# A change to a kernel

A Trainium2 kernel in raw Bass. Each change is traced through the code before it is run; then its result is given, and at the end why.

## The inputs

From the reference program:

~~~python
kernel_name = 'mk_adj_resnorm_d4_adj_r2_2a14a9'
~~~

The reference program's inputs, by name, type and shape:

~~~text
x: float32 [16, 512, 64]
adj: float32 [16, 512, 512]
nodemask: bool [16, 512]
L0_gnn_W1: float32 [64, 128]
L0_gnn_b1: float32 [128]
L0_gnn_W2: float32 [128, 64]
L0_gnn_b2: float32 [64]
L1_gnn_kernel: float32 [64, 64]
L2_gnn_gamma: float32 [64]
L2_gnn_beta: float32 [64]
L2_gnn_W: float32 [64, 64]
L2_gnn_b: float32 [64]
L3_gnn_W1: float32 [64, 64]
L3_gnn_b1: float32 [64]
L3_gnn_W2: float32 [64, 64]
L3_gnn_b2: float32 [64]
L3_gnn_W_ih: float32 [192, 64]
L3_gnn_b_ih: float32 [192]
L3_gnn_W_hh: float32 [192, 64]
L3_gnn_b_hh: float32 [192]
~~~

## The kernel

This version passes the check below. Parts that the changes do not touch are left out, as marked.

~~~python
from contextlib import ExitStack
import concourse.bass as bass
from concourse import mybir
ALU = mybir.AluOpType
ACT = mybir.ActivationFunctionType
DT = mybir.dt
F32, F16, BF16, U16, I16, I32, U8 = DT.float32, DT.float16, DT.bfloat16, DT.uint16, DT.int16, DT.int32, DT.uint8
B, N, C, H = 16, 512, 64, 128
P = 128
NT = N // P
PAIRS = B // 2
G = 16
SPAN = N // G
WORD = 16
NH = N // WORD
K = 6
TRIM, KEEP = 10, 2
QW = (0.25, 0.5, 0.25)
EPS = 1e-5
SLOTS = 4
CW = 8
GROUPS = C // 8
STEEP = 64.0
TAUS = 3
MASKS = NT - 1
FIRST, TAG = 0x7F80, 0x7C
DEEP = 4
HOT = 3
BEFORE, PER_STEP = 10, 7
UNITS = K * GROUPS
TURNS = K + K // 2
def comparators(n):
    p = n // 2
    while p:
        q, r, d = n // 2, 0, p
        while True:
            yield p, r, d
            if q == p:
                break
            d, q, r = q - p, q // 2, p
        p //= 2
def sides(t, p, r, d):
    m = sum(1 for i in range(r, N, 2 * p) if i + p + d <= N)
    low = t[:, :, 0:2 * p * m].rearrange("q a (m t w) -> q a m t w", t=2, w=p)[:, :, :, r // p, :]
    if r:
        high = t[:, :, r + d:r + d + 2 * p * m].rearrange("q a (m t w) -> q a m t w", t=2, w=p)[:, :, :, 0, :]
    else:
        high = t[:, :, 0:2 * p * m].rearrange("q a (m t w) -> q a m t w", t=2, w=p)[:, :, :, 1, :]
    return low, high, m
def staying(t, p, d):
    m = (d + p) // (2 * p)
    blocks = t.rearrange("q a (m t w) -> q a m t w", t=2, w=p)
    return blocks[:, :, 0:m, 0, :], blocks[:, :, N // (2 * p) - m:, 1, :]
def wait(eng, sem, value):
    if not isinstance(value, int) or value > 0:
        eng.wait_ge(sem, value)
def hold(eng, sem, value, passed):
    eng.wait_ge(sem, value)
    eng.sem_inc(passed, 1)
def half(g, h):
    return [(q, g * SLOTS + q, g) for q in range(h * SLOTS // 2, (h + 1) * SLOTS // 2)]
def build(nc, x_in, adj_in, mask_in, w0a, b0a, w0b, b0b, k1, gamma, beta, w2, b2,
          w3a, b3a, w3b, b3b, w_ih, b_ih, w_hh, b_hh, out):
    ctx = ExitStack()
    with ctx:
        def sb(name, shape, dt):
            return ctx.enter_context(nc.sbuf_tensor(name, shape, dt))
        def sem(name):
            return ctx.enter_context(nc.semaphore(name))
        parts_d = nc.dram_tensor("parts_d", [3, B, C, N], BF16, kind="Internal").ap()
        adjt_d = nc.dram_tensor("adjt_d", [B, P, NT, N], BF16, kind="Internal").ap()
# ... lines 72 to 94 left out
        with ExitStack() as bank_ctx:
            ring = [bank_ctx.enter_context(nc.psum_tensor(f"ring{i}", [P, 512], F32)) for i in range(2)]
            bcast = bank_ctx.enter_context(nc.psum_tensor("bcast", [P, 3, 512], F32))
            rows = [bank_ctx.enter_context(nc.psum_tensor(f"rows{i}", [P, 512], F32)) for i in range(2)]
            found_bank = bank_ctx.enter_context(nc.psum_tensor("found_bank", [P, 512], F32))
        nb_sum = nv_sum = ring[1][:, 0:NT]
        bank = [ctx.enter_context(nc.psum_tensor(f"bank{i}", [P, 2, 512], F32)) for i in range(SLOTS)]
        sort_ctx = ExitStack()
        with sort_ctx:
            def ss(name, shape, dt):
                return sort_ctx.enter_context(nc.sbuf_tensor(name, shape, dt))
# ... lines 106 to 123 left out
        def sb(name, shape, dt):
            return first_ctx.enter_context(nc.sbuf_tensor(name, shape, dt))
        upper = sb("upper", [P, N], BF16)
        group_id = sb("group_id", [P, G, C], F16)
        first_tag = sb("first_tag", [P, G, C], BF16)
        group_tag = sb("group_tag", [P, G, C], U16)
        one_u = sb("one_u", [P, C], U16)
        sel_a = sb("sel_a", [P, C * 32], F16)
        eq_bias = sb("eq_bias", [P, 1], F32)
        sel_b = sb("sel_b", [P, P * 16], BF16)
        iota_p = sb("iota_p", [P, 1], I32)
        iota_m = sb("iota_m", [P, 2], I32)
        iota_a = sb("iota_a", [P, 1], F32)
        iota_b = sb("iota_b", [P, 1], F32)
        sum16 = sb("sum16", [P, 8], F32)
        sum_to = sb("sum_to", [P, GROUPS, C], F32)
        ones_b = sb("ones_b", [P, 1], BF16)
        below = sb("below", [P, 2, TAUS, G * C], BF16)
        table = sb("table", [P, 3, 2 * GROUPS, C], BF16)
# ... lines 143 to 167 left out
        own = words[:, 0, :].bitcast(BF16).rearrange("p (g c) -> p g c", g=G)
        picked = sb("picked", [P, 4, TAUS, G * C], U16)
        result = sb("result", [P, 4, NT, TAUS, C], U16)
        pool12 = picked[:, :, :, :].rearrange("p w k n -> p (w k n)")
        idx_at = 9 * NT * TAUS * C
        idx = pool12[:, idx_at:idx_at + 2 * NT * K * C].bitcast(F16).rearrange("p (t k d c) -> p t k d c", t=NT, k=K, d=2)
        idx_b = pool12[:, idx_at + 2 * NT * K * C:idx_at + 3 * NT * K * C].bitcast(BF16).rearrange("p (t n) -> p t n", t=NT)
        idx_t = sb("idx_t", [P, K, N], F16)
        idx_bt = sb("idx_bt", [P, 3, N], BF16)
        near = sb("near", [P, DEEP, N], BF16)
        hot = sb("hot", [P, HOT, 2, N], BF16)
        prod = sb("prod", [P, DEEP, N], F32)
        x_now = sb("x_now", [P, NT, C], F32)
        agg = sb("agg", [P, NT, C], F32)
        hid_t = sb("hid_t", [P, N], F32)
        sum_t = sb("sum_t", [P, N], F32)
        feat_t = sum_t[0:C, :]
        pre = sb("pre", [P, NT, C], F32)
        scaled = sb("scaled", [P, NT, C], F32)
# ... lines 187 to 191 left out
        sb = outer
        def slots(name, shape, dt):
            return [sb(f"{name}{i}", shape, dt) for i in range(SLOTS)]
# ... lines 195 to 209 left out
        bn_mom = sb("bn_mom", [C, 2], F32)
        bn_s = sb("bn_s", [C, 4], F32)
        w2f_s = sb("w2f_s", [C + 1, C], F32)
        root = sb("root", [P, B, NT], F32)
        inv_root = sb("inv_root", [P, B, NT], F32)
        last_mom = sb("last_mom", [P, 2, B, NT], F32)
        last_dev = sb("last_dev", [P, B, NT], F32)
        names = """x_loaded w_loaded const cdone xT_ps xT_ev step_done stay_done swap_ready swap_used parts_ready
            parts_out rank_ready rankT_ps rankT_ev mask_ready mT_ps adj_loaded adjb_ready adjT_ps adjT_ev adj_out
            neighT_ready nb_ps middle_ready apart_ready cnt_ps drop_ready rs_ps kept_ready nv_ps nv_read member_ready cw_ps cw_ev
            tile_read limit_ready mask_made mask_used idx_ready idxT_ps idxT_ev table_in adjl_in bc_ps place_ps
            near_ready hot_ready row_ps prod_ready found_ps x_copied nb_read sum_ps sum_ev x1T_ps x1T_ev h_ps h_ev y_ps z_ready
            sd_ready x1_ready tr_ps split_ready g_ps dve_chain out_done sp_passed pe_passed w23_ready wT_ps
            l1_done bT_ps bn_read bn_var bn_dev bn_shift b2f_ps w2f_ready roots2 cur_ready xt_ps xt_ev lin_ps
            cut_ready agg_ps var_ready dev_ready x3_ready ht_ps ht_ev m1_ps m1_ev m2_ps cut2_ready msg_ps msg_ev
            gate_ps rz_ready cand_ready new_ready graph_done last_var last_dev_ready tile_done""".split()
        S = {n: sem(n) for n in names}
        adjs_in = [sem(f"adjs_in{q}") for q in range(SLOTS)]
        block = ctx.enter_context(nc.Block())
        flat = "p a b -> p (a b)"
        nb, en, f1, f2, s1, s2 = (small[:, n, :] for n in range(6))
        def xb(b):
            return x_all[:, :, b, :]
        @block.sync
        def _(sp):
            for t in range(0, NT, 2):
                sp.dma_start(x_all[:, t], x_in.rearrange("b (t p) c -> t p b c", p=P)[t]).then_inc(S["x_loaded"], 16)
            for dst, src in ((w0a_s[0:C, :], w0a), (w0a_s[C:2 * C, :], w0a), (b0a_s[:, :], b0a.rearrange("(h o) -> h o", o=1)), (w0b_s[:, :], w0b),
                             (b0b_s[:, :], b0b.rearrange("(o c) -> o c", o=1)), (k1_s[:, :], k1), (mask_u[:, :], mask_in),
# ... lines 239 to 245 left out
                             (whh_s[C:C + 1, :], b_hh.rearrange("(o c) -> o c", o=1))):
                sp.dma_start(dst, src).then_inc(S["w_loaded"], 16)
            for s in range(3):
                sp.wait_ge(S["parts_ready"], s + 1)
                for h in range(2):
                    sp.dma_start(parts_d[s].rearrange("(a h) c n -> h c a n", h=2)[h], parts[C * h:C * h + C, s]).then_inc(S["parts_out"], 16)
            def load_adj(b):
                sp.dma_start(adj_f[:, :, :], adj_in[b].rearrange("(t p) n -> p t n", p=P)).then_inc(S["adj_loaded"], 16)
            sp.wait_ge(S["parts_out"], 96)
            load_adj(0)
            def body(b, look, d):
                if look is not None:
                    if not (isinstance(look, int) and look == 0):
                        hold(sp, S["row_ps"], look * UNITS, S["sp_passed"])
                    for q in range(4):
                        for s in range(3):
                            sp.dma_start(table[32 * q:32 * q + 32, s, :, 16 * q:16 * q + 16],
                                         parts_d[s, look].rearrange("(g q) (a e) -> q a g e", q=4, e=16)[q]).then_inc(S["table_in"], 16)
                if b is not None:
                    hold(sp, S["adjT_ev"], NT * b + NT, S["sp_passed"])
                    sp.dma_start(adjt_d[b], adj_t[:, :, :]).then_inc(S["adj_out"], 16)
                if d is not None:
                    if not (isinstance(d, int) and d == 0):
                        hold(sp, S["g_ps"], d * NT, S["sp_passed"])
                    hold(sp, S["adj_out"], 16 * d + 16, S["sp_passed"])
                    sp.dma_start(adj_l[:, :, :], adjt_d[d]).then_inc(S["adjl_in"], 16)
                if b is not None and not (isinstance(b, int) and b == B - 1):
                    hold(sp, S["mask_used"], NT * b + NT, S["sp_passed"])
                    load_adj(b + 1)
            body(0, None, None)
            sp.wait_ge(S["cdone"], 2)
            body(1, 0, None)
            with sp.Fori(2, B - 1) as b:
                body(b, b - 1, b - 2)
            body(B - 1, B - 2, B - 3)
            body(None, B - 1, B - 2)
            body(None, None, B - 1)
            sp.wait_ge(S["l1_done"], 1)
            with sp.Fori(0, B // SLOTS) as g0:
                b0 = g0 * SLOTS
                for q in range(SLOTS):
                    b = b0 + q
                    hold(sp, S["graph_done"], b + 1, S["sp_passed"])
                    sp.dma_start(adj_s[q][:, :, :], adjt_d[b]).then_inc(adjs_in[q], 16)
            for t in range(NT):
                sp.wait_ge(S["tile_done"], t + 1)
                sp.dma_start(out.rearrange("b (t p) c -> t p b c", p=P)[t], x_all[:, t]).then_inc(S["out_done"], 16)
            sp.wait_ge(S["out_done"], 64)
        @block.gpsimd
        def _(g):
            n = [0]
            def made(ins):
                ins.then_inc(S["const"], 1)
                n[0] += 1
            def here():
                g.wait_ge(S["const"], n[0])
# ... lines 302 to 312 left out
            here()
            g.drain().then_inc(S["cdone"], 1)
            g.wait_ge(S["parts_out"], 96)
            made(g.iota(iota_p[:, :], [[1, 1]], base=0, channel_multiplier=1))
            made(g.memset(upper[:, :], 1.0))
            sel_a2 = table[:, 0:2, :, :].bitcast(F16).rearrange("p s g c -> p (s g c)")
            made(g.iota(sel_a2, [[0, C], [1, 32]], base=-16, channel_multiplier=0, allow_small_or_imprecise_dtypes=True))
            made(g.memset(sel_a[:, :], 1.0))
            made(g.memset(sum_to[:, :, :], 0.0))
            made(g.memset(sel_b[:, :], 1.0))
            made(g.memset(sum16[:, :], 1.0))
            made(g.memset(ones_b[:, :], 1.0))
            made(g.memset(below[:, :, :, (G - 1) * C:], 1.0))
            made(g.memset(one_u[:, :], 1.0))
            made(g.memset(first_at[:, (G - 1) * C:], 0.0))
            made(g.iota(group_id[:, :, :], [[1, G], [0, C]], base=0, channel_multiplier=0, allow_small_or_imprecise_dtypes=True))
            made(g.iota(group_tag[:, :, :], [[1024, G], [0, C]], base=0, channel_multiplier=0, allow_small_or_imprecise_dtypes=True))
            here()
            made(g.affine_select(out=upper[:, :], in_=upper[:, :], compare_op=ALU.is_ge, fill=0.0, base=0,
                                 pattern=[[1, N]], channel_multiplier=-1))
            made(g.affine_select(out=sel_a2, in_=sel_a2, compare_op=ALU.is_ge, fill=0.0, base=0,
                                 pattern=[[1, C * 32]], channel_multiplier=-32))
            made(g.affine_select(out=sel_a[:, :], in_=sel_a[:, :], compare_op=ALU.is_ge, fill=0.0, base=C * 32,
                                 pattern=[[1, C * 32]], channel_multiplier=-32))
            made(g.affine_select(out=sel_b[:, :], in_=sel_b[:, :], compare_op=ALU.is_ge, fill=0.0, base=0,
                                 pattern=[[1, P * 16]], channel_multiplier=-16))
            made(g.affine_select(out=sum16[:, :], in_=sum16[:, :], compare_op=ALU.is_ge, fill=0.0, base=0,
                                 pattern=[[-16, 8]], channel_multiplier=1))
            here()
            made(g.affine_select(out=sel_a2, in_=sel_a2, compare_op=ALU.is_ge, fill=0.0, base=31,
                                 pattern=[[-1, C * 32]], channel_multiplier=32))
            made(g.affine_select(out=sel_a[:, :], in_=sel_a[:, :], compare_op=ALU.is_ge, fill=0.0, base=31 - C * 32,
                                 pattern=[[-1, C * 32]], channel_multiplier=32))
            made(g.affine_select(out=sel_b[:, :], in_=sel_b[:, :], compare_op=ALU.is_ge, fill=0.0, base=15,
                                 pattern=[[-1, P * 16]], channel_multiplier=16))
            made(g.affine_select(out=sum16[:, :], in_=sum16[:, :], compare_op=ALU.is_ge, fill=0.0, base=15,
                                 pattern=[[16, 8]], channel_multiplier=-1))
            here()
            made(g.tensor_tensor(sel_a[:, :], sel_a[:, :], sel_a2, ALU.add))
            for g8 in range(GROUPS):
                made(g.tensor_copy(sum_to[:, g8, 8 * g8:8 * g8 + 8], sum16[:, :]))
            here()
            made(g.memset(table[:, :, :, :], 0.0))
            here()
            g.drain().then_inc(S["cdone"], 1)
        @block.tensor
        def _(pe):
# ... lines 360 to 379 left out
            def turn_adj(b):
                for j in range(NT):
                    for i in range(NT):
                        if j == 0:
                            pe.wait_ge(S["adjb_ready"], NT * b + i + 1)
                        if i == 0 and j >= 2:
                            pe.wait_ge(S["adjT_ev"], NT * b + j - 1)
                        ins = tp(bcast[:, j % 2, :].bitcast(BF16)[:, P * i:P * i + P], adj_b[:, i, P * j:P * j + P], identb[:, :])
                    ins.then_inc(S["adjT_ps"], 1)
            issued = [0]
            def units(l, n):
                while l is not None and issued[0] < n:
                    u = issued[0]
                    if u + 2 < UNITS:
                        spread(l, u + 2)
                    lookup(l, u)
                    if u % 2 and u >= 3:
                        total(l, u - 3)
                        total(l, u - 2)
                    issued[0] += 1
            def graph(b, l):
                pe.wait_ge(S["neighT_ready"], b + 1)
                for i in range(NT):
                    for j in range(NT):
                        ins = mm(nb_sum[:, i:i + 1], neigh_t[:, j, P * i:P * i + P], ones_b[:, :], start=(j == 0), stop=(j == NT - 1))
                ins.then_inc(S["nb_ps"], 1)
                for i in range(NT):
                    pe.wait_ge(S["adjT_ev"], NT * b + NT)
                    if i == 1:
                        pe.wait_ge(S["nb_read"], b + 1)
                    if i >= 2:
                        pe.wait_ge(S["apart_ready"], NT * b + i - 1)
                    for j in range(NT):
                        ins = mm(ring[i % 2][:, P * j:N], neigh_t[:, j, P * i:P * i + P], upper[:, 0:N - P * j], start=(j == 0), stop=(j == NT - 1))
                    ins.then_inc(S["cnt_ps"], 1)
                    units(l, i + 1)
                units(l, NT + 1)
                for j in range(NT):
                    pe.wait_ge(S["apart_ready"], NT * b + NT)
                    pe.wait_ge(S["drop_ready"], NT * b + NT)
                    if j >= 2:
                        pe.wait_ge(S["kept_ready"], NT * b + j - 1)
                    mm(ring[j % 2][:, :], identb[:, :], drop1[:, j, :], start=True, stop=False)
                    for i in range(NT):
                        ins = mm(ring[j % 2][:, P * i:P * i + P], drop1[:, i, P * j:P * j + P], identb[:, :], start=False, stop=(i == NT - 1))
                    ins.then_inc(S["rs_ps"], 1)
                    units(l, NT + 2 + j)
                pe.wait_ge(S["kept_ready"], NT * b + NT)
                for i in range(NT):
                    for j in range(NT):
                        ins = mm(nv_sum[:, i:i + 1], kept_t[:, j, P * i:P * i + P], ones_b[:, :], start=(j == 0), stop=(j == NT - 1))
                ins.then_inc(S["nv_ps"], 1)
                units(l, BEFORE)
                pe.wait_ge(S["member_ready"], NT * b + NT)
            def chunk(b, i, n):
                u = CW * i + n
                if u >= 2:
                    pe.wait_ge(S["cw_ev"], NT * CW * b + u - 1)
                for j in range(NT):
                    ins = mm(ring[u % 2][:, :], kept_t[:, j, P * i:P * i + P], member[:, j, n // 2, 512 * (n % 2):512 * (n % 2) + 512],
                             start=(j == 0), stop=(j == NT - 1))
                ins.then_inc(S["cw_ps"], 1)
            def spread(l, u):
                k, g8 = divmod(u, GROUPS)
                at, row = 32 * 8 * g8, (k % 2) * C + 8 * g8
                if u:
                    pe.wait_ge(S["near_ready"], UNITS * l + u)
                elif not (isinstance(l, int) and l == 0):
                    pe.wait_ge(S["near_ready"], UNITS * l)
                mm(bcast[:, 2, :], sel_b[:, 16 * row:16 * row + P], idx_bt[:, k // 2, :], start=True, stop=True).then_inc(S["place_ps"], 1)
                if u:
                    pe.wait_ge(S["hot_ready"], UNITS * l + u)
                mm(bcast[:, 0, :], sel_a[:, at:at + P], idx_t[:, k, :], start=True, stop=True)
                mm(bcast[:, 1, :], sel_a[:, at + P:at + 2 * P], idx_t[:, k, :], start=True, stop=True).then_inc(S["bc_ps"], 1)
            def lookup(l, u):
                k, g8 = divmod(u, GROUPS)
                if u == 0:
                    pe.wait_ge(S["table_in"], 192 * l + 192)
                pe.wait_ge(S["hot_ready"], UNITS * l + u + 1)
                if u >= 2:
                    pe.wait_ge(S["prod_ready"], UNITS * l + u - 1)
                for h in range(2):
                    for s in range(3):
                        ins = mm(rows[u % 2][C * h:C * h + C, :], table[:, s, 2 * g8 + h, :], hot[:, u % HOT, h, :], start=(s == 0), stop=(s == 2))
                ins.then_inc(S["row_ps"], 1)
            def total(l, u):
                g8, h = u % GROUPS, u % 2
                if u == 0 and not (isinstance(l, int) and l == 0):
                    pe.wait_ge(S["sum_ev"], l)
                pe.wait_ge(S["prod_ready"], UNITS * l + u + 1)
                mm(found_bank[C * h:C * h + C, :], sum_to[:, g8, :], prod[:, u % DEEP, :], start=(u < 2), stop=(u == UNITS - 1),
                   skip_group_check=True).then_inc(S["found_ps"], 1)
            def gather(l):
                hold(pe, S["x_copied"], l + 1, S["pe_passed"])
                for i in range(NT):
                    ins = mm(found_bank[0:C, P * i:P * i + P], x_now[:, i, :], ident[:, :], start=False, stop=(i == NT - 1), skip_group_check=True)
                ins.then_inc(S["sum_ps"], 1)
            def dense_first(d):
                pe.wait_ge(S["sum_ev"], d + 1)
                mm(ring[1][:, :], w0a_s[:, :], sum_t[:, :], start=True, stop=True).then_inc(S["h_ps"], 1)
            def dense_second(d):
                pe.wait_ge(S["h_ev"], d + 1)
                for i in range(NT):
                    mm(ring[0][:, C * i:C * i + C], hid_t[:, P * i:P * i + P], w0b_s[:, :], start=True, stop=False)
                    ins = mm(ring[0][:, C * i:C * i + C], ones_row[:, :], b0b_s[:, :], start=False, stop=True)
                ins.then_inc(S["y_ps"], 1)
            def dense_turn(d):
                hold(pe, S["x1_ready"], d + 1, S["pe_passed"])
                for i in range(NT):
                    ins = tp(ring[1][0:C, P * i:P * i + P], pre[:, i, :], ident[:, :])
                ins.then_inc(S["x1T_ps"], 1)
            def dense_third(d):
                pe.wait_ge(S["x1T_ev"], d + 1)
                for i in range(NT):
                    ins = mm(ring[0][:, C * i:C * i + C], feat_t[:, P * i:P * i + P], k1_s[:, :], start=True, stop=True)
                ins.then_inc(S["tr_ps"], 1)
            def dense_last(d):
                pe.wait_ge(S["split_ready"], d + 1)
                pe.wait_ge(S["adjl_in"], 16 * d + 16)
                for i in range(NT):
                    for j in range(NT):
                        for s in range(3):
                            ins = mm(ring[1][:, C * i:C * i + C], adj_l[:, j, P * i:P * i + P], split3[:, s, j, :],
                                     start=(j == 0 and s == 0), stop=(j == NT - 1 and s == 2))
                    ins.then_inc(S["g_ps"], 1)
            def turn_idx(b):
                pe.wait_ge(S["idx_ready"], b + 1)
                for u in range(TURNS):
                    if u >= 2:
                        pe.wait_ge(S["idxT_ev"], TURNS * b + u - 1)
                    for i in range(NT):
                        if u < K:
                            ins = tp(bcast[:, u % 2, :].bitcast(F16)[:, P * i:P * i + P], idx[:, i, u, :, :].rearrange(flat), identh[:, :])
                        else:
                            ins = tp(bcast[:, u % 2, :].bitcast(BF16)[:, P * i:P * i + P], idx_b[:, i, P * (u - K):P * (u - K) + P], identb[:, :])
                    ins.then_inc(S["idxT_ps"], 1)
                pe.wait_ge(S["idxT_ev"], TURNS * b + TURNS)
            def body(b, l, d, more=True):
                issued[0] = 0
                if l is not None:
                    spread(l, 0)
                    spread(l, 1)
                if b is not None:
                    graph(b, l)
                    for n in range(CW):
                        if n == 1:
                            pe.wait_ge(S["nv_read"], b + 1)
                        chunk(b, 0, n)
                        if n in (1, 3, 5):
                            units(l, BEFORE + (n + 1) // 2)
                    for i in range(NT):
                        for s in range(PER_STEP):
                            if i + 1 < NT:
                                chunk(b, i + 1, s)
                            units(l, BEFORE + PER_STEP * i + s + 1)
                        if i + 1 < NT:
                            chunk(b, i + 1, CW - 1)
                    pe.wait_ge(S["cw_ev"], NT * CW * b + NT * CW)
                at = BEFORE + PER_STEP * NT
                units(l, at)
                if d is not None:
                    dense_first(d)
                units(l, at + 2)
                if d is not None:
                    dense_second(d)
                units(l, at + 4)
                if d is not None:
                    dense_turn(d)
                units(l, at + 5)
                if d is not None:
                    dense_third(d)
                units(l, at + 7)
                if d is not None:
                    dense_last(d)
                units(l, UNITS)
                if l is not None:
                    total(l, UNITS - 2)
                    total(l, UNITS - 1)
                    gather(l)
                if b is not None:
                    if more:
                        turn_adj(b + 1)
                        pe.wait_ge(S["adjT_ev"], NT * b + 2 * NT)
                    turn_idx(b)
# ... lines 564 to 585 left out
            def turn(q, k, src):
                for i in range(NT):
                    ins = tp(bank[q][0:C, k, P * i:P * i + P], src[:, i, :], ident[:, :])
                return ins
# ... lines 590 to 639 left out
        def _(act):
# ... lines 641 to 668 left out
            def convert(b):
                act.wait_ge(S["adj_loaded"], 16 * b + 16)
                if not (isinstance(b, int) and b == 0):
                    act.wait_ge(S["rs_ps"], NT * b)
                else:
                    act.wait_ge(S["parts_out"], 96)
                for i in range(NT):
                    run(adj_b[:, i, :], adj_f[:, i, :], ACT.Copy, accum_out=rowsum[:, b, i:i + 1]).then_inc(S["adjb_ready"], 1)
            def keep_turned(b):
                if not (isinstance(b, int) and b == 0):
                    act.wait_ge(S["cw_ps"], NT * CW * b)
                for j in range(NT):
                    act.wait_ge(S["adjT_ps"], NT * b + j + 1)
                    run(neigh_t[:, j, :], bcast[:, j % 2, :].bitcast(BF16)[:, 0:N], ACT.Copy)
                    run(adj_t[:, j, :], bcast[:, j % 2, :].bitcast(BF16)[:, 0:N], ACT.Copy).then_inc(S["adjT_ev"], 1)
            def apart_from(b, i):
                if i == 0:
                    act.wait_ge(S["middle_ready"], b + 1)
                act.wait_ge(S["cnt_ps"], NT * b + i + 1)
                wait(act, S["drop_ready"], NT * b + i - 1)
                run(apart_of[:, i % 2, :], ring[i % 2][:, :], ACT.Abs, bias=s1[:, i:i + 1]).then_inc(S["apart_ready"], 1)
            def chunk(b, i, n):
                u = CW * i + n
                if n == 0:
                    wait(act, S["tile_read"], NT * b + i - 1)
                    wait(act, S["mask_made"], MASKS * b + (i - 1 if i < 2 else i - 2))
                if n == 2:
                    wait(act, S["tile_read"], NT * b + i)
                act.wait_ge(S["cw_ps"], NT * CW * b + u + 1)
                at = slice(512 * (n % 2), 512 * (n % 2) + 512)
                dst = cnt2[:, i % 2, at] if n < 2 else words[:, n // 2, at] if n < 6 else first[:, at]
                run(dst, ring[u % 2][:, :], ACT.Copy).then_inc(S["cw_ev"], 1)
            def mask(b, i, k):
                if k == 0:
                    act.wait_ge(S["limit_ready"], b + 1)
                    act.wait_ge(S["cw_ev"], NT * CW * b + CW * i + 2)
                    wait(act, S["mask_used"], NT * b + i - 1)
                ins = run(below[:, i % 2, k, 0:(G - 1) * C], cnt2[:, i % 2, 0:(G - 1) * C], ACT.Sigmoid,
                          bias=edge[:, i, k:k + 1], scale=-STEEP)
                if k == 2:
                    ins.then_inc(S["mask_made"], 1)
            spread_to = [0]
            def units(l, n):
                while l is not None and spread_to[0] < min(n, UNITS):
                    spread(l, spread_to[0])
                    spread_to[0] += 1
            def spread(l, u):
                act.wait_ge(S["place_ps"], UNITS * l + u + 1)
                if u >= DEEP:
                    act.wait_ge(S["prod_ready"], UNITS * l + u - DEEP + 1)
                run(near[:, u % DEEP], bcast[:, 2, :], ACT.Copy).then_inc(S["near_ready"], 1)
                act.wait_ge(S["bc_ps"], UNITS * l + u + 1)
                if u >= HOT:
                    act.wait_ge(S["row_ps"], UNITS * l + u - HOT + 1)
                run(hot[:, u % HOT].rearrange(flat), bcast[:, 0:2, :].rearrange(flat), ACT.Relu, bias=eq_bias[:, :]).then_inc(S["hot_ready"], 1)
            def hidden(d):
                act.wait_ge(S["h_ps"], d + 1)
                run(hid_t[:, :], ring[1][:, :], ACT.Relu, bias=b0a_s[:, :]).then_inc(S["h_ev"], 1)
            def root_of(d, n):
                act.wait_ge(S["z_ready"], 3 * d + n + 1)
                run(inv[:, n % 2, :], small[:, 13 if n == 1 else 14, :], ACT.Sqrt).then_inc(S["sd_ready"], 1)
            def feature(d):
                act.wait_ge(S["x1T_ps"], d + 1)
                run(feat_t[:, :], ring[1][0:C, :], ACT.Copy).then_inc(S["x1T_ev"], 1)
            def keep_sum(l, d):
                act.wait_ge(S["sum_ps"], l + 1)
                if d is not None:
                    act.wait_ge(S["tr_ps"], d + 1)
                run(sum_t[:, :], found_bank[:, :], ACT.Copy).then_inc(S["sum_ev"], 1)
            def body(b, l, d, more=True):
                spread_to[0] = 0
                if l is not None:
                    run(x_now[:, :, :], xb(l), ACT.Copy).then_inc(S["x_copied"], 1)
                units(l, 2)
                if b is not None:
                    for i in range(NT):
                        apart_from(b, i)
                        units(l, i + 3)
                    units(l, BEFORE + 2)
                    for n in range(CW):
                        chunk(b, 0, n)
                        if n in (1, 3, 5):
                            units(l, BEFORE + 2 + (n + 1) // 2)
                    for i in range(NT):
                        for s in range(PER_STEP):
                            if i + 1 < NT:
                                chunk(b, i + 1, s)
                                if s in (3, 4, 5):
                                    mask(b, i + 1, s - 3)
                            units(l, BEFORE + 2 + PER_STEP * i + s + 1)
                        if i + 1 < NT:
                            chunk(b, i + 1, CW - 1)
                at = BEFORE + PER_STEP * NT + 2
                units(l, at)
                if d is not None:
                    hidden(d)
                units(l, at + 2)
                if d is not None:
                    root_of(d, 0)
                units(l, at + 4)
                if d is not None:
                    root_of(d, 1)
                    feature(d)
                units(l, at + 6)
                if b is not None and more:
                    convert(b + 1)
                units(l, UNITS)
                if d is not None:
                    root_of(d, 2)
                if l is not None:
                    keep_sum(l, d)
                if b is not None:
                    if more:
                        keep_turned(b + 1)
                    for u in range(TURNS):
                        act.wait_ge(S["idxT_ps"], TURNS * b + u + 1)
                        run(idx_t[:, u, :] if u < K else idx_bt[:, u - K, :], bcast[:, u % 2, :].bitcast(F16 if u < K else BF16)[:, 0:N], ACT.Copy).then_inc(S["idxT_ev"], 1)
# ... lines 786 to 831 left out
        def _(dve):
# ... lines 833 to 835 left out
            def did(ins):
                ins.then_inc(S["dve_chain"], 1)
                count[0] += 1
                return count[0]
            def need(n):
                if n > 0:
                    dve.wait_ge(S["dve_chain"], n)
            def then(ins):
                need(did(ins))
            def restart():
                need(count[0])
                dve.sem_clear(S["dve_chain"])
                count[0] = 0
            def tell(name):
                need(count[0])
                v.engine_nop().then_inc(S[name], 1)
            dve.wait_ge(S["cdone"], 1)
            dve.wait_ge(S["xT_ev"], PAIRS)
            def apart(t, m, p):
                return t.rearrange("q (a m w) -> q a m w", a=PAIRS, w=p)
# ... lines 856 to 901 left out
            def rank_bits(b):
                then(v.tensor_copy(rank_u[:, 0], rank_t[:, :, b, :]))
                did(ts(rank_u[:, 1], rank_u[:, 0], SPAN - 1, None, ALU.bitwise_and))
                then(ts(rank_u[:, 2], rank_u[:, 0], 5, None, ALU.logical_shift_right))
                did(v.tensor_copy(group_of[:, :, :], rank_u[:, 2]))
                did(ts(shares[:, 2].bitcast(U16), rank_u[:, 1], -256.0, 16384.0, ALU.mult, ALU.add))
                did(ts(rank_u[:, 0], rank_u[:, 0], WORD - 1, None, ALU.bitwise_and))
                then(ts(rank_u[:, 1], rank_u[:, 1], 4, None, ALU.logical_shift_right))
                then(tt(rank_u[:, 2], one_u[:, :].unsqueeze(1).to_broadcast([P, NT, C]), rank_u[:, 0], ALU.logical_shift_left))
                then(tt(shares[:, 1], rank_u[:, 2], rank_u[:, 1], ALU.mult))
                then(tt(shares[:, 0], rank_u[:, 2], shares[:, 1], ALU.subtract))
# ... lines 913 to 925 left out
            def graph(b, l):
# ... lines 927 to 933 left out
                members(b, 2)
                dve.wait_ge(S["nb_ps"], b + 1)
                did(ts(en, nb_sum, float(TRIM), None, ALU.is_gt))
                then(ts(small_u[:, 0, :], nb_sum, 1.0, None, ALU.add))
# ... lines 938 to 946 left out
                for i in range(NT):
                    dve.wait_ge(S["apart_ready"], NT * b + i + 1)
                    stt(out=drop1[:, i, :], in0=apart_of[:, i % 2, :], scalar=s2[:, i:i + 1], in1=adj_b[:, i, :], op0=ALU.is_equal, op1=ALU.mult).then_inc(S["drop_ready"], 1)
                    units(l, i + 1)
                members(b, 3)
                units(l, NT + 1)
                for j in range(NT):
                    dve.wait_ge(S["rs_ps"], NT * b + j + 1)
                    then(stt(out=kept_t[:, j, :], in0=ring[j % 2][:, :], scalar=0.0, in1=neigh_t[:, j, :], op0=ALU.is_equal, op1=ALU.mult))
                    tt(kept_t[:, j, P * j:P * j + P], kept_t[:, j, P * j:P * j + P], identb[:, :], ALU.add).then_inc(S["kept_ready"], 1)
                    units(l, NT + 2 + j)
                dve.wait_ge(S["nv_ps"], b + 1)
                for t in range(3):
                    did(ts(mult3[:, :, t], nv_sum, float(t + 1), -float(t + 1), ALU.mult, ALU.add))
# ... lines 961 to 965 left out
                ts(edge[:, :, :], limit[:, :, :], 0.5, STEEP, ALU.add, ALU.mult).then_inc(S["limit_ready"], 1)
                for t in range(3):
                    did(ts(weight[:, :, t, 1], frac3[:, :, t], QW[t] / 4, None, ALU.mult))
                units(l, BEFORE)
                need(count[0])
                for t in range(3):
                    did(ts(weight[:, :, t, 0], weight[:, :, t, 1], -1.0, QW[t], ALU.mult, ALU.add))
                need(count[0])
            def value(l, u):
                dve.wait_ge(S["row_ps"], UNITS * l + u + 1)
                if u >= DEEP:
                    dve.wait_ge(S["found_ps"], UNITS * l + u - DEEP + 1)
                stt(out=prod[:, u % DEEP, :], in0=near[:, u % DEEP, :], scalar=iota_b[:, :], in1=rows[u % 2][:, :], op0=ALU.is_equal, op1=ALU.mult).then_inc(S["prod_ready"], 1)
            valued = [0]
            def units(l, n):
                while l is not None and valued[0] < n:
                    value(l, valued[0])
                    valued[0] += 1
            def select(b, i, l):
                at, cnt = BEFORE + PER_STEP * i, cnt2[:, i % 2]
                dve.wait_ge(S["cw_ev"], NT * CW * b + CW * i + 2)
                last, starts = (G - 1) * C, picked[:, 3].bitcast(BF16)
                need(count[0])
# ... lines 989 to 995 left out
                units(l, at + 1)
                dve.wait_ge(S["cw_ev"], NT * CW * b + CW * i + 6)
                need(count[0])
                if i == 0:
# ... lines 1000 to 1002 left out
                units(l, at + 2)
                dve.wait_ge(S["cw_ev"], NT * CW * b + CW * i + CW)
                ts(first[:, :].bitcast(U16), first[:, :].bitcast(U16), FIRST, None, ALU.bitwise_and).then_inc(S["dve_chain"], 1)
                count[0] += 1
# ... lines 1007 to 1015 left out
                dve.wait_ge(S["tile_read"], NT * b + i + 1)
                tt(starts, starts, first_at[:, :].unsqueeze(1).to_broadcast([P, TAUS, G * C]), ALU.mult).then_inc(S["mask_used"], 1)
                units(l, at + 5)
                need(count[0])
# ... lines 1020 to 1028 left out
            def r3(n):
                return result[:, n].rearrange("p t k c -> p (t k c)")
            tmp = [pool12[:, big * n:big * n + big] for n in range(9)]
            q3 = "p (q c) -> p q c"
            def rows_of(t):
                return t.rearrange(q3, c=C)
            def coarse(s):
                return idx[:, :, :, 0, :].rearrange("p t (q s) c -> p t q s c", s=2)[:, :, :, s, :].rearrange("p t q c -> p (t q) c")
            def fine(s):
                return idx_b[:, :, :].rearrange("p t (q s c) -> p t q s c", s=2, c=C)[:, :, :, s, :].rearrange("p t q c -> p (t q) c")
            def pop(word, x2, x4, x8, t):
                then(ts(t, word, 1, 0x5555, ALU.logical_shift_right, ALU.bitwise_and))
                then(tt(x2, word, t, ALU.subtract))
                did(ts(t, x2, 2, 0x3333, ALU.logical_shift_right, ALU.bitwise_and))
                then(ts(x4, x2, 0x3333, None, ALU.bitwise_and))
                then(tt(x4, x4, t, ALU.add))
                then(ts(t, x4, 4, None, ALU.logical_shift_right))
                then(tt(t, t, x4, ALU.add))
                then(ts(x8, t, 0x0F0F, None, ALU.bitwise_and))
# ... lines 1048 to 1051 left out
            def bits_start():
                then(ts(t, cx, 1023, None, ALU.bitwise_and))
                lim = limit[:, :, :].rearrange("p i t -> p (i t)").unsqueeze(2).to_broadcast([P, NT * TAUS, C])
                then(tt(rows_of(r), lim, rows_of(t), ALU.subtract))
# ... lines 1056 to 1074 left out
            def bits_second():
                then(ts(t, x8, 255, None, ALU.bitwise_and))
                then(tt(bit, r, t, ALU.is_ge))
                did(tt(t, t, bit, ALU.mult))
                then(ts(sh, bit, 3, None, ALU.logical_shift_left))
                then(tt(r, r, t, ALU.subtract))
# ... lines 1081 to 1125 left out
            def norm_a():
                for i in range(NT):
                    did(v.bn_stats(stats[:, i, :], pre[:, i, :]))
                need(count[0])
                for i in range(NT):
                    did(v.bn_aggr(moments[:, i, :], stats[:, i, :]))
                need(count[0])
                then(ts(small[:, 14, :], moments[:, :, 1], EPS, None, ALU.add))
                tell("z_ready")
            def norm_b():
                then(v.reciprocal(inv[:, 0, :], inv[:, 0, :]))
                for i in range(NT):
                    did(ts(pre[:, i, :], pre[:, i, :], moments[:, i, 0:1], inv[:, 0, i:i + 1], ALU.subtract, ALU.mult))
                need(count[0])
            def ffn_end(l):
                dve.wait_ge(S["y_ps"], l + 1)
                for i in range(NT):
                    did(stt(out=pre[:, i, :], in0=ring[0][:, C * i:C * i + C], scalar=mask_t[:, i, bass.ds(l, 1)], in1=x_all[:, i, l, :], op0=ALU.mult, op1=ALU.add))
                need(count[0])
                norm_a()
            def gcn_start(l):
                dve.wait_ge(S["sd_ready"], 3 * l + 1)
                norm_b()
                tell("x1_ready")
                then(ts(small[:, 12, :], rowsum[:, l, :], 1.0, None, ALU.add))
                did(ts(small[:, 11, :], small[:, 12, :], 0.0, None, ALU.is_gt))
                then(ts(small[:, 13, :], small[:, 12, :], 1e-30, None, ALU.max))
                tell("z_ready")
                dve.wait_ge(S["sd_ready"], 3 * l + 2)
                then(v.reciprocal(inv[:, 1, :], inv[:, 1, :]))
                then(tt(inv[:, 1, :], inv[:, 1, :], small[:, 11, :], ALU.mult))
            def gcn_middle(l):
                dve.wait_ge(S["tr_ps"], l + 1)
                product = ring[0][:, 0:NT * C].rearrange("p (t c) -> p t c", t=NT)
                then(tt(scaled[:, :, :], product, inv[:, 1, :].unsqueeze(2).to_broadcast([P, NT, C]), ALU.mult))
                split()
                tell("split_ready")
            def split():
                then(v.tensor_copy(split3[:, 0], scaled[:, :, :]))
                then(tt(agg[:, :, :], scaled[:, :, :], split3[:, 0], ALU.subtract))
                then(v.tensor_copy(split3[:, 1], agg[:, :, :]))
                then(tt(split3[:, 2], agg[:, :, :], split3[:, 1], ALU.subtract))
            def gcn_end(l):
                dve.wait_ge(S["g_ps"], NT * l + NT)
                then(tt(scaled[:, :, :].rearrange(flat), ring[1][:, 0:NT * C], scaled[:, :, :].rearrange(flat), ALU.add))
                for i in range(NT):
                    did(ts(scaled[:, i, :], scaled[:, i, :], inv[:, 1, i:i + 1], 0.0, ALU.mult, ALU.max))
                need(count[0])
                then(tt(pre[:, :, :], pre[:, :, :], scaled[:, :, :], ALU.add))
                norm_a()
            def gcn_done(l):
                dve.wait_ge(S["sd_ready"], 3 * l + 3)
                norm_b()
                then(v.tensor_copy(xb(l), pre[:, :, :]))
            def body(b, l, d):
                valued[0] = 0
                if b is not None:
                    graph(b, l)
                    for i in range(NT):
                        select(b, i, l)
                at = BEFORE + PER_STEP * NT
                units(l, at)
                need(count[0]) if count[0] else None
                if b is not None:
                    bits_start()
                units(l, at + 1)
                if b is not None:
                    bits_first(l, at)
                units(l, at + 2)
                if d is not None:
                    ffn_end(d)
                units(l, at + 3)
                if b is not None:
                    pop(wl, x2, x4, x8, t)
                units(l, at + 4)
                if d is not None:
                    gcn_start(d)
                units(l, at + 5)
                if b is not None:
                    bits_second()
                units(l, at + 6)
                if d is not None:
                    gcn_middle(d)
                if b is not None:
                    bits_third(l, at)
                units(l, at + 8)
                if d is not None:
                    gcn_end(d)
                if b is not None:
                    bits_next(l, at)
                    tell("idx_ready")
                units(l, UNITS)
                if d is not None:
                    gcn_done(d)
                restart()
# ... lines 1221 to 1252 left out
            def cut3(q, name):
                then(v.tensor_copy(cut[q][:, 0], scl[q][:, :, :]))
                then(tt(rest[q][:, :, :], scl[q][:, :, :], cut[q][:, 0], ALU.subtract))
                then(v.tensor_copy(cut[q][:, 1], rest[q][:, :, :]))
                tt(cut[q][:, 2], rest[q][:, :, :], cut[q][:, 1], ALU.subtract).then_inc(S[name], 1)
            def moments_of(q, src):
                for i in range(NT):
                    did(v.bn_stats(stat[q][:, i, :], src[:, i, :]))
                need(count[0])
                for i in range(NT):
                    did(v.bn_aggr(mom[q][:, i, :], stat[q][:, i, :]))
                need(count[0])
            def spread_of(t):
                return t.unsqueeze(2).to_broadcast([P, NT, C])
            def per_tile(bank_half):
                return bank_half[:, 0:NT * C].rearrange("p (t c) -> p t c", t=NT)
# ... lines 1269 to 1329 left out
_INS = ['x', 'adj', 'nodemask', 'L0_gnn_W1', 'L0_gnn_b1', 'L0_gnn_W2', 'L0_gnn_b2', 'L1_gnn_kernel', 'L2_gnn_gamma',
        'L2_gnn_beta', 'L2_gnn_W', 'L2_gnn_b', 'L3_gnn_W1', 'L3_gnn_b1', 'L3_gnn_W2', 'L3_gnn_b2', 'L3_gnn_W_ih',
        'L3_gnn_b_ih', 'L3_gnn_W_hh', 'L3_gnn_b_hh']
_OUTS = [((B, N, C), 'float32')]
def kernel(**inputs):
# ... lines 1335 to 1340 left out
    for name in _INS:
# ... lines 1342 to 1345 left out
        args.append(nc.dram_tensor(f"in_{name}_dram", a.shape, _mybir.dt.from_np(a.dtype), kind="ExternalInput").ap())
    for i, (shape, dtype) in enumerate(_OUTS):
        dt = _mybir.dt.from_np(_np.dtype(dtype))
        args.append(nc.dram_tensor(f"out_{i}_dram", shape, dt, kind="ExternalOutput").ap())
# ... lines 1350 to 1353 left out
~~~

## The check

Each version is built for the chip and then run in the instruction-level simulator with its race detector on. The run must end, and the outputs must be finite and agree with the reference within bounds. A version can fail by a data race, a semaphore race, a deadlock, NaN or inf, wrong values, a read of memory that it has not written, or a refusal by the build. The simulator fills memory that was never written with NaN and refuses most reads of bytes that still belong to an earlier tile.

## Change 1, to the kernel above

~~~diff
--- before.py
+++ after.py
@@ -26,6 +26,7 @@
 FIRST, TAG = 0x7F80, 0x7C
 DEEP = 4
 HOT = 3
+NEAR = 6
 BEFORE, PER_STEP = 10, 7
 UNITS = K * GROUPS
 TURNS = K + K // 2
@@ -130,7 +131,6 @@
         one_u = sb("one_u", [P, C], U16)
         sel_a = sb("sel_a", [P, C * 32], F16)
         eq_bias = sb("eq_bias", [P, 1], F32)
-        sel_b = sb("sel_b", [P, P * 16], BF16)
         iota_p = sb("iota_p", [P, 1], I32)
         iota_m = sb("iota_m", [P, 2], I32)
         iota_a = sb("iota_a", [P, 1], F32)
@@ -174,7 +174,7 @@
         idx_b = pool12[:, idx_at + 2 * NT * K * C:idx_at + 3 * NT * K * C].bitcast(BF16).rearrange("p (t n) -> p t n", t=NT)
         idx_t = sb("idx_t", [P, K, N], F16)
         idx_bt = sb("idx_bt", [P, 3, N], BF16)
-        near = sb("near", [P, DEEP, N], BF16)
+        near = sb("near", [P, NEAR, N], BF16)
         hot = sb("hot", [P, HOT, 2, N], BF16)
         prod = sb("prod", [P, DEEP, N], F32)
         x_now = sb("x_now", [P, NT, C], F32)
@@ -216,7 +216,7 @@
         last_dev = sb("last_dev", [P, B, NT], F32)
         names = """x_loaded w_loaded const cdone xT_ps xT_ev step_done stay_done swap_ready swap_used parts_ready
             parts_out rank_ready rankT_ps rankT_ev mask_ready mT_ps adj_loaded adjb_ready adjT_ps adjT_ev adj_out
-            neighT_ready nb_ps middle_ready apart_ready cnt_ps drop_ready rs_ps kept_ready nv_ps nv_read member_ready cw_ps cw_ev
+            near_in neighT_ready nb_ps middle_ready apart_ready cnt_ps drop_ready rs_ps kept_ready nv_ps nv_read member_ready cw_ps cw_ev
             tile_read limit_ready mask_made mask_used idx_ready idxT_ps idxT_ev table_in adjl_in bc_ps place_ps
             near_ready hot_ready row_ps prod_ready found_ps x_copied nb_read sum_ps sum_ev x1T_ps x1T_ev h_ps h_ev y_ps z_ready
             sd_ready x1_ready tr_ps split_ready g_ps dve_chain out_done sp_passed pe_passed w23_ready wT_ps
@@ -253,6 +253,16 @@
                 sp.dma_start(adj_f[:, :, :], adj_in[b].rearrange("(t p) n -> p t n", p=P)).then_inc(S["adj_loaded"], 16)
             sp.wait_ge(S["parts_out"], 96)
             load_adj(0)
+            def places(l, lo, hi):
+                for u in range(lo, hi):
+                    k, g8 = divmod(u, GROUPS)
+                    row = (k % 2) * C + 8 * g8
+                    if u == 0:
+                        hold(sp, S["idxT_ev"], TURNS * l + TURNS, S["sp_passed"])
+                    if u >= NEAR:
+                        hold(sp, S["prod_ready"], UNITS * l + u - NEAR + 1, S["sp_passed"])
+                    sp.dma_start(near[:, u % NEAR, :],
+                                 idx_bt[row:row + 8, k // 2, :].unsqueeze(1).to_broadcast([8, 16, N])).then_inc(S["near_in"], 16)
             def body(b, look, d):
                 if look is not None:
                     if not (isinstance(look, int) and look == 0):
@@ -261,6 +271,7 @@
                         for s in range(3):
                             sp.dma_start(table[32 * q:32 * q + 32, s, :, 16 * q:16 * q + 16],
                                          parts_d[s, look].rearrange("(g q) (a e) -> q a g e", q=4, e=16)[q]).then_inc(S["table_in"], 16)
+                    places(look, 0, NEAR)
                 if b is not None:
                     hold(sp, S["adjT_ev"], NT * b + NT, S["sp_passed"])
                     sp.dma_start(adjt_d[b], adj_t[:, :, :]).then_inc(S["adj_out"], 16)
@@ -269,9 +280,13 @@
                         hold(sp, S["g_ps"], d * NT, S["sp_passed"])
                     hold(sp, S["adj_out"], 16 * d + 16, S["sp_passed"])
                     sp.dma_start(adj_l[:, :, :], adjt_d[d]).then_inc(S["adjl_in"], 16)
+                if look is not None:
+                    places(look, NEAR, BEFORE + PER_STEP * NT)
                 if b is not None and not (isinstance(b, int) and b == B - 1):
                     hold(sp, S["mask_used"], NT * b + NT, S["sp_passed"])
                     load_adj(b + 1)
+                if look is not None:
+                    places(look, BEFORE + PER_STEP * NT, UNITS)
             body(0, None, None)
             sp.wait_ge(S["cdone"], 2)
             body(1, 0, None)
@@ -319,7 +334,6 @@
             made(g.iota(sel_a2, [[0, C], [1, 32]], base=-16, channel_multiplier=0, allow_small_or_imprecise_dtypes=True))
             made(g.memset(sel_a[:, :], 1.0))
             made(g.memset(sum_to[:, :, :], 0.0))
-            made(g.memset(sel_b[:, :], 1.0))
             made(g.memset(sum16[:, :], 1.0))
             made(g.memset(ones_b[:, :], 1.0))
             made(g.memset(below[:, :, :, (G - 1) * C:], 1.0))
@@ -334,8 +348,6 @@
                                  pattern=[[1, C * 32]], channel_multiplier=-32))
             made(g.affine_select(out=sel_a[:, :], in_=sel_a[:, :], compare_op=ALU.is_ge, fill=0.0, base=C * 32,
                                  pattern=[[1, C * 32]], channel_multiplier=-32))
-            made(g.affine_select(out=sel_b[:, :], in_=sel_b[:, :], compare_op=ALU.is_ge, fill=0.0, base=0,
-                                 pattern=[[1, P * 16]], channel_multiplier=-16))
             made(g.affine_select(out=sum16[:, :], in_=sum16[:, :], compare_op=ALU.is_ge, fill=0.0, base=0,
                                  pattern=[[-16, 8]], channel_multiplier=1))
             here()
@@ -343,8 +355,6 @@
                                  pattern=[[-1, C * 32]], channel_multiplier=32))
             made(g.affine_select(out=sel_a[:, :], in_=sel_a[:, :], compare_op=ALU.is_ge, fill=0.0, base=31 - C * 32,
                                  pattern=[[-1, C * 32]], channel_multiplier=32))
-            made(g.affine_select(out=sel_b[:, :], in_=sel_b[:, :], compare_op=ALU.is_ge, fill=0.0, base=15,
-                                 pattern=[[-1, P * 16]], channel_multiplier=16))
             made(g.affine_select(out=sum16[:, :], in_=sum16[:, :], compare_op=ALU.is_ge, fill=0.0, base=15,
                                  pattern=[[16, 8]], channel_multiplier=-1))
             here()
@@ -441,12 +451,7 @@
                 ins.then_inc(S["cw_ps"], 1)
             def spread(l, u):
                 k, g8 = divmod(u, GROUPS)
-                at, row = 32 * 8 * g8, (k % 2) * C + 8 * g8
-                if u:
-                    pe.wait_ge(S["near_ready"], UNITS * l + u)
-                elif not (isinstance(l, int) and l == 0):
-                    pe.wait_ge(S["near_ready"], UNITS * l)
-                mm(bcast[:, 2, :], sel_b[:, 16 * row:16 * row + P], idx_bt[:, k // 2, :], start=True, stop=True).then_inc(S["place_ps"], 1)
+                at = 32 * 8 * g8
                 if u:
                     pe.wait_ge(S["hot_ready"], UNITS * l + u)
                 mm(bcast[:, 0, :], sel_a[:, at:at + P], idx_t[:, k, :], start=True, stop=True)
@@ -713,10 +718,6 @@
                     spread(l, spread_to[0])
                     spread_to[0] += 1
             def spread(l, u):
-                act.wait_ge(S["place_ps"], UNITS * l + u + 1)
-                if u >= DEEP:
-                    act.wait_ge(S["prod_ready"], UNITS * l + u - DEEP + 1)
-                run(near[:, u % DEEP], bcast[:, 2, :], ACT.Copy).then_inc(S["near_ready"], 1)
                 act.wait_ge(S["bc_ps"], UNITS * l + u + 1)
                 if u >= HOT:
                     act.wait_ge(S["row_ps"], UNITS * l + u - HOT + 1)
@@ -972,10 +973,11 @@
                     did(ts(weight[:, :, t, 0], weight[:, :, t, 1], -1.0, QW[t], ALU.mult, ALU.add))
                 need(count[0])
             def value(l, u):
+                dve.wait_ge(S["near_in"], 16 * (UNITS * l + u + 1))
                 dve.wait_ge(S["row_ps"], UNITS * l + u + 1)
                 if u >= DEEP:
                     dve.wait_ge(S["found_ps"], UNITS * l + u - DEEP + 1)
-                stt(out=prod[:, u % DEEP, :], in0=near[:, u % DEEP, :], scalar=iota_b[:, :], in1=rows[u % 2][:, :], op0=ALU.is_equal, op1=ALU.mult).then_inc(S["prod_ready"], 1)
+                stt(out=prod[:, u % DEEP, :], in0=near[:, u % NEAR, :], scalar=iota_b[:, :], in1=rows[u % 2][:, :], op0=ALU.is_equal, op1=ALU.mult).then_inc(S["prod_ready"], 1)
             valued = [0]
             def units(l, n):
                 while l is not None and valued[0] < n:
~~~

### Trace

1. Hunks in order.
 - Constant `NEAR = 6`.
 - `sel_b` (SBUF, 4096 B per partition) goes, with its memset and two `affine_select` calls.
 - `near` grows from 4 to 6 slots of 1024 B.
 - New semaphore `near_in`.
 - New SP function `places`, a DMA from `idx_bt` rows to `near[:, u % 6]`, called for units 0..5, 6..37 and 38..47.
 - PE `spread` loses the placement matmul into `bcast[:, 2]`, the `near_ready` waits and the `place_ps` increment.
 - ACT `spread` loses the copy into `near` and its `place_ps` and `prod_ready` waits.
 - DVE `value` gains a wait on `near_in` and indexes `near` by `u % NEAR`.

2. Space and names. SBUF changes by +2048 − 4096 bytes, so it shrinks. `made` counts `n[0]` itself, so `here()` follows the removed constants. The printed code has no remaining wait on `near_ready` or `place_ps`.

3. Does the DMA place the same values? The old `sel_b[:, 16*row:16*row+P]` had a 1 where q = row + m//16, so partition m received row + m//16. The source is now `idx_bt[row:row + 8, k // 2, :].unsqueeze(1).to_broadcast([8, 16, N])`: partition row+a, repeated 16 times, for output partition 16a+r. For u=0, row is 0. For u=9 (k=1, g8=1), row is 72. For u=47 (k=5, g8=7), row is 120, ending at partition 127. These match. Both sides are BF16, so SP needs no cast. The Trainium skill's DMA page allows a source to repeat and takes partitions from dim 0; here dim 0 steps one partition and the step-0 dim stays inside. The destination names each element once.

4. Is the operand pair accepted? The destination is [128, 512] and the source [8, 16, 512]; both hold 65536 elements in the same flattened order. Other printed DMAs have equal shapes, so acceptance of the differing rank rests on the builder. No printed line settles it, and no hardware rule refuses the two patterns. It remains a residual build risk.

5. Is `idx_bt` written before SP reads it? At u=0, `hold(sp, S["idxT_ev"], TURNS * l + TURNS, ...)` needs 9 for l=0, 18 for l=1, 144 for l=15. ACT increments it with each of the nine copies, the last three of which write `idx_bt`. The increments are attached to the copies, so the data is there.

6. Can ACT overwrite `idx_bt` while a DMA still reads it? The ACT copies for b come after `keep_sum(l, d)`, which waits `sum_ps` ≥ l+1. PE reaches `gather` after `total(l, 47)`, which waits `prod_ready` 48l+48. DVE's value 47 waited `near_in` ≥ 768(l+1), the full count of every DMA issued so far. Every read has ended by then.

7. Reuse of `near` slots. u=6 takes slot 0 and waits `prod_ready` ≥ 48l+1, so value 0 has finished reading. u=37 takes slot 1 and waits 48l+32, which is value 31, the same slot. u=47 (slot 5) waits 48l+42, value 41. Across rounds u=0..5 carry no `prod_ready` wait, and 48 is a multiple of 6. Slot 0 was last read by value 42 of l−1. The `idxT_ev` wait for l lies after `keep_sum(l-1)` on ACT and hence after `prod_ready` 48l. That covers all six slots.

8. Can `near_in` be met by the wrong increments? Up to six DMAs are in flight on one semaphore. Value u waits 16(48l+u+1), an intermediate count while later DMAs are pending. The Trainium skill warns that on silicon a later DMA's early completions can fill the count. This is the most serious suspicion. How the check orders DMAs of one SP queue can be read from printed dependencies of the version that passes. `keep_turned(b)` overwrites the single `adj_t`, and its waits are `cw_ps`, `adjT_ps` and, through `convert`, `adj_loaded` and, past the first graph, `rs_ps`. In the printed lines, completion of `adj_out(b-1)`, which reads `adj_t`, is implied only by `load_adj(b)` being later on SP's queue. In addition `hold(sp, S["adj_out"], 16 * d + 16, ...)` with d=b−2 is an intermediate count, with b−1 and b already issued. The detector accepts both, which points to in-order completion of a queue in the check. Under that model `near_in` at 16(48l+u+1) means DMA u. The silicon hazard stays, and so does a risk that the detector distinguishes the cases.

9. Does the SP queue deadlock? Take b=2, look=1, d=0. Table loads wait `row_ps` 48. Places 0..5 wait `idxT_ev` 18, made at the end of ACT `body(1)`. That body needs `adj_loaded` for graph 2, which SP issued in its own `body(1)` after `mask_used` 8. `adjT_ev` 12 comes from the same ACT body, before the idx copies. Places 6..37 need at most value 31. DVE reaches the last `mask_used` of graph 2 before `units(l, 36)` and needs nothing from `load_adj(3)` to get there. SP then passes `mask_used` 12 and loads.

10. The tail of that round: ACT's `convert(3)` sits after spreads up to 45 and waits for this load. Spread 45 needs `row_ps` of lookup 42, which needs value 40. DMA 40 is issued after `load_adj(3)` and waits value 34, already possible. `places(look, 38, 48)` depends on values only up to 41. In SP `body(1, 0, None)`, places(0, 0, 6) waits for 9, produced by ACT `body(0)`, whose adjacency for graph 1 was loaded in SP `body(0)`. In `body(None, 15, 14)` the load of `adj_l` waits `g_ps` 56, produced by PE `body(15)`. No cycle appears.

11. Waits removed on PE. For u=0 `spread` now writes `bcast[:, 0]` with no wait of its own. Its previous readers are ACT's idx copies, and `turn_idx` ends with a wait for all nine `idxT_ev`. The hot read of unit 47 precedes `lookup(47)` through `hot_ready`. Later units wait `hot_ready` 48l+u. ACT's write to `hot` keeps its `row_ps` wait.

12. First use of the memory: `near` may lie over sort buffers, but SP writes it only after `idxT_ev` 9, which follows the DVE work of graph 0. Phase two on SP waits `l1_done`. The interiors of `select`, `graph`, `bits_first`, `bits_next` and `bits_third` are partly left out; nothing is assumed of them.

13. Weighing. Values agree, slot reuse is ordered, and no cycle was found. The riskiest access is DVE's read of `near[:, u % NEAR]`, closed by `dve.wait_ge(S["near_in"], 16 * (UNITS * l + u + 1))` given in-order completion of SP's queue in the check. Behind it rank a semaphore race report on that shared count and a refusal over the differing ranks. The forecast is a pass.

Verdict before the run: it passes the check (chance of passing: 71 in 100).

### Result

The version failed with a semaphore race.

~~~text
SemaphoreRace: DVE (I-9236) waits for semaphore $122 near_in >= 16, which can be met by SP (I-105) (incremented it to 16) and also by SP (I-110) (incremented it to 96): on hardware the wait may pass after either.
~~~

## Trying a fix

Step 8 found it: six `places` DMAs of units 0 to 5 share `near_in`, and 96 = 6 x 16, so value 0's wait for 16 accepts I-110's increment as well as I-105's. Giving each `near` slot its own semaphore is enough, because its refill follows its reader's `prod_ready`.

~~~diff
--- before.py
+++ after.py
@@ -217,5 +217,5 @@
         names = """x_loaded w_loaded const cdone xT_ps xT_ev step_done stay_done swap_ready swap_used parts_ready
             parts_out rank_ready rankT_ps rankT_ev mask_ready mT_ps adj_loaded adjb_ready adjT_ps adjT_ev adj_out
-            near_in neighT_ready nb_ps middle_ready apart_ready cnt_ps drop_ready rs_ps kept_ready nv_ps nv_read member_ready cw_ps cw_ev
+            neighT_ready nb_ps middle_ready apart_ready cnt_ps drop_ready rs_ps kept_ready nv_ps nv_read member_ready cw_ps cw_ev
             tile_read limit_ready mask_made mask_used idx_ready idxT_ps idxT_ev table_in adjl_in bc_ps place_ps
             near_ready hot_ready row_ps prod_ready found_ps x_copied nb_read sum_ps sum_ev x1T_ps x1T_ev h_ps h_ev y_ps z_ready
@@ -226,4 +226,5 @@
         S = {n: sem(n) for n in names}
         adjs_in = [sem(f"adjs_in{q}") for q in range(SLOTS)]
+        nears_in = [sem(f"nears_in{s}") for s in range(NEAR)]
         block = ctx.enter_context(nc.Block())
         flat = "p a b -> p (a b)"
@@ -263,5 +264,5 @@
                         hold(sp, S["prod_ready"], UNITS * l + u - NEAR + 1, S["sp_passed"])
                     sp.dma_start(near[:, u % NEAR, :],
-                                 idx_bt[row:row + 8, k // 2, :].unsqueeze(1).to_broadcast([8, 16, N])).then_inc(S["near_in"], 16)
+                                 idx_bt[row:row + 8, k // 2, :].unsqueeze(1).to_broadcast([8, 16, N])).then_inc(nears_in[u % NEAR], 16)
             def body(b, look, d):
                 if look is not None:
@@ -974,5 +975,5 @@
                 need(count[0])
             def value(l, u):
-                dve.wait_ge(S["near_in"], 16 * (UNITS * l + u + 1))
+                dve.wait_ge(nears_in[u % NEAR], 16 * (UNITS // NEAR * l + u // NEAR + 1))
                 dve.wait_ge(S["row_ps"], UNITS * l + u + 1)
                 if u >= DEEP:
~~~

Each slot receives 48 / 6 = 8 loads a round, so value u waits for 16(8l + u // 6 + 1) on its own semaphore. The next load there is held by `prod_ready` of that value, or across rounds by `idxT_ev`, so no uncounted increment can arrive early. Five more semaphores are used, likely within the 256 on the core, of which some are reserved. The remaining risk is a fault behind this first message, such as a data race on `near` or `idx_bt`; the traced waits appear to cover both. Chance of passing: 84 in 100.

The patched version passed the check.

The run confirms that one semaphore per `near` slot removes the race, and the check finds no second fault behind it; the patched version was not run on a chip. The patch cures the fault: at most one load is in flight per semaphore. It keeps all six slots and the DMA placement, and gives up only five more semaphores. No other printed wait needs the same mend.

## Why change 1 failed

The rule is in the Trainium skill's DMA page: a transfer's 16 is made of separate increments from engines that finish independently, so a later transfer's increments can fill an earlier count. On a chip, value 0 could read part of `near[:, 0, :]` before it lands. Before the change ACT wrote `near` ahead of `hot`, and DVE's `row_ps` wait, reached through `hot_ready` and `lookup`, covered that copy.

The trace in hindsight. Step 8 went wrong. It cited the page's warning, saw "up to six DMAs" on one semaphore, and then set the warning aside because the reuse of `adj_t` and the `adj_out` wait pass: "The detector accepts both, which points to in-order completion of a queue in the check." Neither shows a completion order, and the DMA page says that completion is not FIFO per issuing engine. The reuse of `adj_t` needs only the end of a read: within one ring a later packet's write comes after an earlier packet's read, and `load_adj(b)` is queued behind the `adj_out` transfer that reads `adj_t`, both over 128 partitions.

The `adj_out` and `near_in` waits differ. An increment that a wait did not count is also safe when it is ordered after those that it counted. SP issues each `adj_out` transfer after `hold(sp, S["adjT_ev"], NT * b + NT, ...)`. That follows the `adj_loaded` count of a load queued behind the previous `adj_out` transfer, both over 128 partitions. By the page's strongly ordered increments, the earlier transfer's count is then complete. Nothing comparable stands between u = 0 and u = 5 in `places(look, 0, NEAR)`.

The kernel's own `adjs_in[q]`, one semaphore per slot, has the same form; the lines that wait on it are left out. Step 6 stands: at value 47 the count 768(l+1) is the sum of all DMAs issued. Step 7 is right that a slot's refill waits for the value that read the slot. That the slot's earlier DMA had landed by then rests on step 8, and so does the forecast of step 13.

To carry over. When a copy moves to DMAs that fill a ring of slots, count the transfers in flight on each semaphore at every wait. If a wait asks for less than the total already issued, later transfers can meet it, whatever queue they share, unless something orders their increments after the counted ones or after the wait.
